# A change to a kernel

A Trainium2 kernel in raw Bass for eight cores. Each change is traced through the code before it is run; then its result is given, and at the end why.

## The inputs

From the reference program:

~~~python
kernel_name = 'mk_seq_postln_d1_jaxref_1024_cd1a77'
~~~

The reference program's inputs, by name, type and shape, before any split over the cores:

~~~text
L0_attn_x: float32 [16, 2048, 1024]
L0_attn_w_qkv: float32 [1024, 3072]
L0_attn_w_out: float32 [2048, 1024]
L0_attn_alpha: float32 [16]
L0_attn_beta: float32 [16]
L0_ffn_w_gate: int32 [3072, 1024]
L0_ffn_w_up: int32 [3072, 1024]
L0_ffn_w_down: int32 [1024, 3072]
~~~

## The kernel

This version passes the check below. Parts that the changes do not touch are left out, as marked.

~~~python
import numpy as np
import ml_dtypes
from contextlib import ExitStack
import concourse.bass as bass
import concourse.mybir as mybir
from concourse.bass_utils import run_bass_kernel_spmd
F32 = mybir.dt.float32
BF16 = mybir.dt.bfloat16
I32 = mybir.dt.int32
AF = mybir.ActivationFunctionType
OP = mybir.AluOpType
NCORE = 8
SEQ = 2
T = 2048
DM = 1024
NH = 16
ST = 512
NST = T // ST
NCH = ST // 128
NJ = DM // 128
NU = 3072 // 128
NCK = NU // 2
NPR = NJ // 2
NSG = SEQ * NST
NR = 14
NR0 = 8
NHELD = 3
W_STEPS = 2 * NJ
N_STEPS = NU
NSTEP = NSG * W_STEPS + (NSG - 1) * N_STEPS
S127_2 = float(np.float32(1.0) / (np.float32(127.0) * np.float32(127.0)))
INV_EPS = 1.0e6
CV = {
# ... lines 34 to 40 left out
PE_PRO = ("k0 q0 v0 k1 den0.0 den0.1 q1 v1 tx0 tx1 tx2 tx3 k2 hk0 den1.0 den1.1 "
# ... lines 42 to 45 left out
PE_CY = ("k0 w0 v0 w1 q0 n0.0 den0.0 n0.1 den0.1 k1 n1.0 n1.1 v1 q1 "
# ... lines 47 to 49 left out
ACT_PRO = ("ek0 eq0 ek1 rc0.0 rc0.1 eq1 ex0 ex1 ex2 ex3 ek2 rc1.0 rc1.1 xk0 "
# ... lines 51 to 55 left out
ACT_CY = ("ek0 sqa0 eq0 sqa1 rc0.0 rc0.1 ek1 sqb0 eq1 sqb1 "
# ... lines 57 to 59 left out
DVE_PRO = ("kphi0 sk0.0 sk0.1 qphi0 dr0.0 dr0.1 kv0 sv0.0 sv0.1 stc0 nu0.0 "
# ... lines 61 to 73 left out
DVE_CY = ("kphi0 sk0.0 sk0.1 z0.0 z0.1 z0.2 z0.3 kv0 sv0.0 sv0.1 z1.0 z1.1 "
# ... lines 75 to 82 left out
PE_END = ("w0 w1 n0.0 n0.1 n1.0 n1.1 g0 g1 g2 g3 g4 g5 g6 g7 g8 g9 g10 g11 "
          "g12 g13 g14 g15 g16 g17 g18 g19 g20 g21 g22 g23 f0 f1 f2 f3")
ACT_END = ("sqa0 sqa1 s0 s1 sqb0 s2 sqb1 s3 s4 s5 s6 s7 s8 s9 s10 s11 s12 s13 "
           "s14 s15 s16 s17 s18 s19 s20 s21 s22 s23 fsq0 fsq1 fsq2 fsq3")
DVE_END = ("z0.0 z0.1 z0.2 z0.3 z1.0 z1.1 nma0 z1.2 z1.3 nma1 y0 y1 r0.0 r0.1 "
# ... lines 88 to 91 left out
FROM_NEXT = ("k", "v", "q", "den", "ek", "eq", "rc", "kphi", "sk", "kv", "sv",
             "qphi", "dr", "stc", "nu", "of", "wp", "tx",
             "ex")
HELD = ("hk", "hv", "hq", "xk", "xv", "xq")
W_PARTS = {"wa": range(0, 4), "wb": range(4, 6), "wc": range(6, NJ)}
FROM_LAST = ("n", "r", "nmb", "sqb", "o")
def steps(pro, first, cyc, end):
    for cy in range(-1, NSG):
        order = pro if cy < 0 else first if cy == 0 else cyc
        for tok in (order if cy + 1 < NSG else end).split():
            kind = tok.rstrip("0123456789.")
            nums = tok[len(kind):].split(".")
            sg = cy
            if kind in FROM_NEXT:
                sg = cy + 1
            elif kind in FROM_LAST:
                sg = cy - 1
            elif kind in HELD:
                sg = 1
            if 0 <= sg < NSG:
                yield kind, sg, int(nums[0]), int(nums[-1])
def w_step(sg, h2, j):
    return (0 if sg == 0 else W_STEPS + 40 * (sg - 1)) + h2 * NJ + j
def n_step(sg, h2, m):
    return W_STEPS + 40 * sg + (W_STEPS if sg + 1 < NSG else 0) + h2 * NCK + m
def ring_source(n):
    if n < W_STEPS:
        return "w", 0, n // NJ, n % NJ
    sg, r = divmod(n - W_STEPS, 40)
    if sg + 1 < NSG:
        if r < W_STEPS:
            return "w", sg + 1, r // NJ, r % NJ
        r -= W_STEPS
    return "n", sg, r // NCK, r % NCK
def g_last(m):
    return 0
def u_last(m):
    return 0
def d_last(i):
    return 1 if i % 3 == 2 else 0
def gu_cast(kind, M):
    last = g_last if kind == "g" else u_last
    return M // NCK <= last(M % NCK)
def gu_stored(kind, M):
    last = g_last if kind == "g" else u_last
    return M // NCK == last(M % NCK)
def is_cast(n):
    kind, sg, h2, i = ring_source(n)
    return sg == 0 if kind == "w" else sg <= d_last(h2 * NCK + i)
def is_stored(n):
    kind, sg, h2, i = ring_source(n)
    return sg == (0 if kind == "w" else d_last(h2 * NCK + i))
def ring_slot(n):
    return n % NR0 if n < W_STEPS else (n - W_STEPS) % NR
def ring_last(n):
    if n < W_STEPS + NR0:
        return n - NR0
    return n - NR if n >= W_STEPS + NR else -1
def ring_next(n):
    return n + NR0 if n < W_STEPS else n + NR
def ring_loads(n):
    return 16 * sum(is_cast(k) == is_cast(n) and ring_slot(k) == ring_slot(n)
                    for k in range(n + 1))
def held(idx):
    return NPR <= idx < NPR + NHELD
def held_no(t, a):
    return 3 * a + "kvq".index(t)
def live(idx):
    return idx - min(max(idx - NPR, 0), NHELD)
def early(M):
    return 3 <= M < 6
def early_no(kind, M):
    return M - 3 + (3 if kind == "u" else 0)
def gu_before(M):
    return M - 6 if 6 <= M < 9 else M - 3
def gu_loads(kind, M):
    return 16 * sum(gu_cast(kind, k) == gu_cast(kind, M) and not early(k)
                    for k in range(M % 3, M + 1, 3))
def gu_stores(kind, M):
    return 16 * sum(gu_stored(kind, k) and not early(k)
                    for k in range(M % 3, M + 1, 3))
def ring_stores(n):
    return 16 * sum(is_stored(k) and ring_slot(k) == ring_slot(n)
                    for k in range(n + 1))
def build_nc():
    nc = bass.Bass("TRN2", target_bir_lowering=False,
                   dynamic_dma_scratch_size=8192)
    x_in = nc.dram_tensor("x", [SEQ, T, DM], F32, kind="ExternalInput").ap()
    wq_in = nc.dram_tensor("wq", [12, 128, 2048], F32,
                           kind="ExternalInput").ap()
    wo_in = nc.dram_tensor("wo", [W_STEPS, 128, 1024], F32,
                           kind="ExternalInput").ap()
    wg_in = nc.dram_tensor("wg", [NCK, 128, 2048], I32,
                           kind="ExternalInput").ap()
    wu_in = nc.dram_tensor("wu", [NCK, 128, 2048], I32,
                           kind="ExternalInput").ap()
    wd_in = nc.dram_tensor("wd", [N_STEPS, 128, 1024], I32,
                           kind="ExternalInput").ap()
    ab_in = nc.dram_tensor("ab", [1, 2 * NH], F32, kind="ExternalInput").ap()
    cv_in = nc.dram_tensor("cv", [128, 8], F32, kind="ExternalInput").ap()
    ident_in = nc.dram_tensor("ident", [128, 128], BF16,
                              kind="ExternalInput").ap()
    bones_in = nc.dram_tensor("bones", [128, 128], BF16,
                              kind="ExternalInput").ap()
    ones1_in = nc.dram_tensor("ones1", [1, 128], F32, kind="ExternalInput").ap()
    out_d = nc.dram_tensor("out", [SEQ, T, DM], F32, kind="ExternalOutput").ap()
    wq_s = nc.dram_tensor("wq_s", [12, 128, 2048], BF16, kind="Internal").ap()
    wg_s = nc.dram_tensor("wg_s", [NCK, 128, 2048], BF16, kind="Internal").ap()
    wu_s = nc.dram_tensor("wu_s", [NCK, 128, 2048], BF16, kind="Internal").ap()
    wo_s = nc.dram_tensor("wo_s", [W_STEPS, 128, 1024], BF16,
                          kind="Internal").ap()
    wd_s = nc.dram_tensor("wd_s", [N_STEPS, 128, 1024], BF16,
                          kind="Internal").ap()
    ctx = ExitStack()
    e = ctx.enter_context
    def sb(name, cols, dt, parts=128):
        return e(nc.sbuf_tensor(name, [parts, cols], dt))
    cv_sb = sb("cv_sb", 8, F32)
    bones_sb = sb("bones_sb", 128, BF16)
    ident_sb = sb("ident_sb", 128, BF16)
    ones1_sb = sb("ones1_sb", 128, F32, 1)
# ... lines 213 to 217 left out
    wq_buf = sb("wq_buf", 3 * 2048, BF16)
    wg_buf = sb("wg_buf", 3 * 2048, BF16)
    wu_buf = sb("wu_buf", 3 * 2048, BF16)
    ring = sb("ring", NR * 1024, BF16)
    xT = sb("xT", NJ * ST, BF16)
    work = sb("work", NCH * DM, F32)
    ebuf = sb("ebuf", 1024, F32)
    kphi = sb("kphi", 1024, F32)
    kvb = sb("kvb", 1024, F32)
    qb = [sb(f"qb{i}", 1024, F32) for i in range(2)]
    runs = sb("runs", 8 * ST, F32)
    denr = [sb(f"denr{i}", 1024, BF16) for i in range(2)]
    denc = [sb(f"denc{i}", 1024, F32) for i in range(2)]
    concat = sb("concat", 2 * NJ * ST, BF16)
    y1T = sb("y1T", NJ * ST, BF16)
    xy = [sb(f"xy{i}", NCH * DM, BF16) for i in range(3)]
    sgb = [sb(f"sgb{i}", ST, BF16) for i in range(4)]
    hbuf = sb("hbuf", NU * ST, BF16)
    junk = sb("junk", DM, BF16)
    stat = sb("stat", 48, F32)
    for name, (idx, val) in CV.items():
        nc.const_aps.register(F32, val, cv_sb[:, idx:idx + 1])
    A_ps = e(nc.psum_tensor("A_ps", [128, 1024], F32))
    B_ps = e(nc.psum_tensor("B_ps", [128, 1024], F32))
    C_ps = e(nc.psum_tensor("C_ps", [128, 1024], F32))
    D_ps = e(nc.psum_tensor("D_ps", [128, 1024], F32))
    def bank(c):
        return (C_ps, D_ps)[c // 2][:, (c % 2) * 512:(c % 2) * 512 + 512]
    def w_bank(sg, h2, c):
        if sg == NSG - 1 and h2 == 1:
            return f_bank(c // 2, c % 2)
        return bank(c)
    def n_bank(sg, h2, c):
        return w_bank(sg + 1, h2, c)
    def f_bank(c, h2):
        return (A_ps, B_ps, C_ps, D_ps)[c][:, h2 * 512:h2 * 512 + 512]
    def f_tile(i):
        if i < 14:
            return ring[:, i * 1024:i * 1024 + 1024]
        if i < 22:
            return runs[:, (i - 14) * 512:(i - 14) * 512 + 512].bitcast(BF16)
        return ebuf[:, (i - 22) * 512:(i - 22) * 512 + 512].bitcast(BF16)
    def ring_at(n):
        return ring[:, ring_slot(n) * 1024:ring_slot(n) * 1024 + 1024]
    def wq_home(idx, t):
        if idx == 2:
            return ring[:, NR0 * 1024 + t * 2048:NR0 * 1024 + (t + 1) * 2048]
        buf = wg_buf if idx == 0 else wu_buf if idx == 1 else wq_buf
        return buf[:, t * 2048:(t + 1) * 2048]
    def held_at(t, a):
        if a == 2:
            return wq_home(2, "kqv".index(t)).bitcast(F32)
        o = "kvq".index(t) * 2048 + a * 6144
        return hbuf[:, o:o + 2048].bitcast(F32)
    def gu_home(kind, M):
        if not early(M):
            buf = wg_buf if kind == "g" else wu_buf
            return buf[:, M % 3 * 2048:M % 3 * 2048 + 2048]
        if kind == "u" and M > 3:
            o = 6144 + (0 if M == 4 else 4096)
            return hbuf[:, o:o + 2048]
        o = (0, 4096, 6144)[M - 3] if kind == "g" else 2048
        return ring[:, o:o + 2048]
    def held_bank(n):
        if n >= 6:
            return B_ps if n == 8 else A_ps
        return (C_ps, D_ps)[n % 2]
    def t_bank(c):
        return bank(c).bitcast(BF16).rearrange("p (j t) -> p j t", j=NJ)
    def t_cols(dst, c):
        return dst.ap().rearrange("p (j t) -> p j t", j=NJ)[
            :, :, c * 128:(c + 1) * 128]
    def sem(name):
        return e(nc.semaphore(name))
    s_const = sem("s_const")
    s_x0 = [sem(f"s_x0{i}") for i in range(NCH)]
    s_xbf = [sem(f"s_xbf{i}") for i in range(NSG)]
    s_xt = sem("s_xt")
    s_yt = sem("s_yt")
    s_wq = [sem(f"s_wq{i}") for i in range(3)]
    s_wg = [sem(f"s_wg{i}") for i in range(3)]
    s_wu = [sem(f"s_wu{i}") for i in range(3)]
    s_ring = [sem(f"s_ring{i}") for i in range(NR)]
    c_wq = [sem(f"c_wq{i}") for i in range(12)]
    c_wg = [sem(f"c_wg{i}") for i in range(3)]
    c_wu = [sem(f"c_wu{i}") for i in range(3)]
    c_ring = [sem(f"c_ring{i}") for i in range(NR)]
    s_out = sem("s_out")
    s_wdl = sem("s_wdl")
    s_fin = sem("s_fin")
    st_wq = [sem(f"st_wq{i}") for i in range(12)]
    st_wg = [sem(f"st_wg{i}") for i in range(3)]
    st_wu = [sem(f"st_wu{i}") for i in range(3)]
    st_ring = [sem(f"st_ring{i}") for i in range(NR)]
    p_bc = sem("p_bc")
    p_tx = sem("p_tx")
    p_ty = sem("p_ty")
    p_k = sem("p_k")
    p_v = sem("p_v")
    p_q = sem("p_q")
    p_den = sem("p_den")
    p_held = sem("p_held")
    p_ring = sem("p_ring")
    p_g = sem("p_g")
    p_u = sem("p_u")
    p_f = sem("p_f")
    a_ex = sem("a_ex")
    a_held = sem("a_held")
    a_ey = sem("a_ey")
    a_dec = sem("a_dec")
    a_k = sem("a_k")
    a_q = sem("a_q")
    a_ln = sem("a_ln")
    a_rc = sem("a_rc")
    a_sil = sem("a_sil")
    a_sq = sem("a_sq")
    a_lnv = sem("a_lnv")
    a_rsta = sem("a_rsta")
    a_rstb = sem("a_rstb")
    v_ex = sem("v_ex")
    v_dec = sem("v_dec")
    v_dc = sem("v_dc")
    v_kphi = sem("v_kphi")
    v_kv = sem("v_kv")
    v_q = sem("v_q")
    v_scan = sem("v_scan")
    v_st = sem("v_st")
    v_dr = sem("v_dr")
    v_nu = sem("v_nu")
    v_of = sem("v_of")
    v_z = sem("v_z")
    v_add = sem("v_add")
    v_nma = sem("v_nma")
    v_nmb = sem("v_nmb")
    v_y1 = sem("v_y1")
    v_h = sem("v_h")
    v_r2 = sem("v_r2")
    v_o = sem("v_o")
    def cvap(name, parts=128):
        return cv_sb[0:parts, CV[name][0]:CV[name][0] + 1]
    def ring_landed(eng, n):
        eng.wait_ge((c_ring if is_cast(n) else s_ring)[ring_slot(n)], ring_loads(n))
    def gu_landed(eng, kind, M):
        if early(M):
            eng.wait_ge(c_wq[early_no(kind, M)], 32)
            return
        if kind == "g":
            done = c_wg if gu_cast(kind, M) else s_wg
        else:
            done = c_wu if gu_cast(kind, M) else s_wu
        eng.wait_ge(done[M % 3], gu_loads(kind, M))
    def wq_landed(eng, idx, t):
        if idx < NPR:
            eng.wait_ge(c_wq[3 * idx + t], 16)
        elif idx < 2 * NPR:
            eng.wait_ge(c_wq[9 + t], 16)
        else:
            eng.wait_ge(s_wq[t], 16 * (idx - 2 * NPR + 1))
    def wq_stored(eng, i):
        eng.wait_ge(st_wq[i], 16)
    def gu_kept(eng, kind, m):
        M = (g_last(m) if kind == "g" else u_last(m)) * NCK + m
        if early(M):
            eng.wait_ge(st_wq[early_no(kind, M)], 32)
            return
        eng.wait_ge((st_wg if kind == "g" else st_wu)[m % 3],
                    gu_stores(kind, M))
    def ring_stored(eng, n):
        if is_stored(n):
            eng.wait_ge(st_ring[ring_slot(n)], ring_stores(n))
    def wo_kept(eng, i):
        ring_stored(eng, w_step(0, i // NJ, i % NJ))
    def wd_kept(eng, i):
        ring_stored(eng, n_step(d_last(i), i // NCK, i % NCK))
    def x_t(sg):
        return xT if sg else y1T
    def two(ap):
        return ap.rearrange("p (o t) -> p o t", o=2)
    def q_twice(a, jj):
        return qb[a % 2][:, jj * 512:(jj + 1) * 512].rearrange(
            "p (o t) -> p o t", o=1).broadcast_to([128, 2, 512])
    def ks_runs(jj):
        return runs[:, jj * 2048 + 1024:jj * 2048 + 2048]
    def kv_runs(jj):
        return runs[:, jj * 2048:jj * 2048 + 1024]
    block = e(nc.Block())
    @block.sync
    def _(s):
        for dst, src in ((cv_sb, cv_in), (bones_sb, bones_in),
                         (ident_sb, ident_in), (ones1_sb, ones1_in), (ab_sb, ab_in)):
            s.dma_start(out=dst[:], in_=src).then_inc(s_const, 16)
        def store_wq(i):
            wq_landed(s, i // 3, i % 3)
            s.dma_start(out=wq_s[i], in_=wq_home(i // 3, i % 3)).then_inc(
                st_wq[i], 16)
        def store_ring(n):
            if n < NSTEP and is_stored(n):
                kind, sg, h2, i = ring_source(n)
                ring_landed(s, n)
                s.dma_start(
                    out=wo_s[h2 * NJ + i] if kind == "w" else wd_s[h2 * NCK + i],
                    in_=ring_at(n)).then_inc(st_ring[ring_slot(n)], 16)
        def x_transpose(sg):
            s.wait_ge(s_xbf[sg], 64)
            s.wait_ge(p_q, live(4 * sg))
            for c in range(NCH):
                s.dma_start(
                    out=t_cols(xT, c),
                    in_=xy[sg % 3][:, c * DM:(c + 1) * DM].rearrange(
                        "p (j f) -> p j f", j=NJ),
                    transpose=True).then_inc(s_xt, 16)
        def y1_transpose(sg):
            for c in range(NCH):
                s.wait_ge(v_y1, sg * 4 + c + 1)
                s.wait_ge(p_u, NU * sg)
                s.dma_start(
                    out=t_cols(y1T, c),
                    in_=xy[sg % 3][:, c * DM:(c + 1) * DM].rearrange(
                        "p (j f) -> p j f", j=NJ),
                    transpose=True).then_inc(s_yt, 16)
        def load_wq(idx, t):
            i = 3 * (idx % NPR) + t
            wq_stored(s, i)
            if idx == 2 * NPR:
                wq_stored(s, 9 + t)
            s.wait_ge((p_k, p_q, p_v)[t], live(idx))
            s.dma_start(out=wq_buf[:, t * 2048:(t + 1) * 2048],
                        in_=wq_s[i]).then_inc(s_wq[t], 16)
        def load_gu(M):
            sg, m = divmod(M, NCK)
            slot = M % 3
            for kind, buf, src, used, done in (
                    ("g", wg_buf, wg_s, p_g, s_wg),
                    ("u", wu_buf, wu_s, p_u, s_wu)):
                if gu_cast(kind, M):
                    continue
                gu_kept(s, kind, m)
                if gu_stored(kind, M - 3):
                    gu_kept(s, kind, (M - 3) % NCK)
                s.wait_ge(used, 2 * (M - 2))
                s.dma_start(out=buf[:, slot * 2048:(slot + 1) * 2048],
                            in_=src[m]).then_inc(done[slot], 16)
        def store_gu(kind, M):
            if M >= NSG * NCK or not gu_stored(kind, M):
                return
            st = (st_wg if kind == "g" else st_wu)[M % 3]
            if early(M):
                st = st_wq[early_no(kind, M)]
            gu_landed(s, kind, M)
            s.dma_start(out=(wg_s if kind == "g" else wu_s)[M % NCK],
                        in_=gu_home(kind, M)).then_inc(st, 16)
        def load_ring(n):
            if n >= NSTEP or is_cast(n):
                return
            kind, sg, h2, i = ring_source(n)
            i += h2 * (NJ if kind == "w" else NCK)
            if kind == "w":
                wo_kept(s, i)
            else:
                wd_kept(s, i)
            if ring_last(n) >= 0:
                s.wait_ge(p_ring, ring_last(n) + 1)
                ring_stored(s, ring_last(n))
            else:
                s.wait_ge(v_kv, NPR + NHELD)
                s.wait_ge(a_q, NPR + NHELD)
            if W_STEPS <= n < W_STEPS + NR0:
                kind2, M = (("g", 3), ("u", 3), ("g", 4), ("g", 5))[
                    (n - W_STEPS) // 2]
                s.wait_ge(p_g if kind2 == "g" else p_u, 2 * M + 2)
                gu_kept(s, kind2, M)
            s.dma_start(out=ring_at(n), in_=(wo_s if kind == "w" else wd_s)[i]
                        ).then_inc(s_ring[ring_slot(n)], 16)
        def load_f(i):
            if i == 0:
                s.wait_ge(p_ring, NSTEP)
            elif i == 14:
                s.wait_ge(v_of, 2 * NPR * NSG)
            elif i == 22:
                s.wait_ge(v_q, NPR * NSG)
            wd_kept(s, i)
            s.dma_start(out=f_tile(i), in_=wd_s[i]).then_inc(s_wdl, 16)
        def store_last(c):
            r0 = (NST - 1) * ST + c * 128
            s.wait_ge(v_o, 4 * (NSG - 1) + c + 1)
            s.dma_start(out=out_d[SEQ - 1, r0:r0 + 128, :],
                        in_=work[:, c * DM:(c + 1) * DM]).then_inc(s_fin, 16)
        for i in range(12):
            store_wq(i)
        for n in range(NR0):
            store_ring(n)
        for M in (0, 2, 1):
            store_gu("g", M)
        for M in (0, 2, 1):
            store_gu("u", M)
        for kind, sg, a, b in steps("", PE_C0, PE_CY, PE_END):
            if kind in ("k", "v", "q"):
                idx = sg * NPR + a
                if idx + 1 < NPR * NSG:
                    load_wq(idx + 1, "kqv".index(kind))
                if kind == "q" and a == NPR - 1 and sg + 1 < NSG:
                    x_transpose(sg + 1)
            elif kind == "hk":
                for n in range(NR0, NR0 + 4):
                    store_ring(n)
            elif kind == "hv":
                for n in range(NR0 + 4, 2 * NR0):
                    store_ring(n)
            elif kind == "w" and sg:
                for j in range(NJ):
                    store_ring(w_step(sg, a, j) + 6)
                    load_ring(ring_next(w_step(sg, a, j)))
            elif kind == "n":
                for m in range(6 * b, 6 * b + 6):
                    store_ring(n_step(sg, a, m) + 6)
                    load_ring(ring_next(n_step(sg, a, m)))
                if a == 0 and b == 0 and sg + 1 < NSG:
                    y1_transpose(sg + 1)
            elif kind == "g" and a % 2 == 1:
                m = a // 2
                if sg == 0 and m == 0:
                    store_gu("u", 4)
                    store_gu("g", 3)
                    store_gu("u", 3)
                elif sg == 0 and m == 1:
                    store_gu("g", 4)
                    store_gu("g", 5)
                    store_gu("u", 5)
                elif sg == 0 and (m < 5 or 8 <= m < 11):
                    store_gu("g", m + (4 if m < 5 else 1))
                    store_gu("u", m + (4 if m < 5 else 1))
                if sg == 0 and m == 6:
                    for n in range(W_STEPS, W_STEPS + NR):
                        load_ring(n)
                M = sg * NCK + m + 3
                if M < NSG * NCK:
                    load_gu(M)
                if sg == NSG - 1 and a < 16:
                    for i in range(3):
                        load_f(m * 3 + i)
            elif kind == "f":
                store_last(a)
        s.wait_ge(s_fin, 64)
    @block.gpsimd
    def _(g):
        def cast_x(sg):
            sq, st = divmod(sg, NST)
            if sg >= 3:
                g.wait_ge(v_r2, 8 * (sg - 2))
            for c in range(NCH):
                r0 = st * ST + c * 128
                g.dma_start(out=xy[sg % 3][:, c * DM:(c + 1) * DM],
                            in_=x_in[sq, r0:r0 + 128, :]).then_inc(
                                s_xbf[sg], 16)
        def cast_x0():
            for c in range(NCH):
                g.dma_start(out=xy[0][:, c * DM:(c + 1) * DM],
                            in_=x_in[0, c * 128:c * 128 + 128, :]).then_inc(
                                s_x0[c], 16)
        def cast_wq(i):
            g.dma_start(out=wq_home(i // 3, i % 3),
                        in_=wq_in[i]).then_inc(c_wq[i], 16)
        def cast_gu(kind, M):
            if M >= NSG * NCK or not gu_cast(kind, M):
                return
            slot = M % 3
            buf, src, used, done = ((wg_buf, wg_in, p_g, c_wg) if kind == "g"
                                    else (wu_buf, wu_in, p_u, c_wu))
            if M >= 3:
                g.wait_ge(used, 2 * (gu_before(M) + 1))
                if gu_stored(kind, gu_before(M)):
                    gu_kept(g, kind, gu_before(M) % NCK)
            else:
                a = 0 if kind == "g" else 1
                g.wait_ge((p_k, p_q, p_v)[M], a + 1)
                g.wait_ge(p_held, held_no("kqv"[M], a) + 1)
                wq_stored(g, 3 * a + M)
            g.dma_start(out=buf[:, slot * 2048:(slot + 1) * 2048],
                        in_=src[M % NCK]).then_inc(done[slot], 16)
        def cast_early(kind, M):
            if kind == "u" and M == 4:
                g.wait_ge(a_k, NPR + 2)
            elif kind == "u" and M == 5:
                g.wait_ge(a_q, NPR + 2)
            else:
                n = NJ + (2 if kind == "u" else (0, 4, 6)[M - 3])
                g.wait_ge(p_ring, n + 2)
                ring_stored(g, n)
                ring_stored(g, n + 1)
            g.dma_start(out=gu_home(kind, M),
                        in_=(wg_in if kind == "g" else wu_in)[M]).then_inc(
                            c_wq[early_no(kind, M)], 16)
        def cast_ring(n):
            if n >= NSTEP or not is_cast(n):
                return
            kind, sg, h2, i = ring_source(n)
            if ring_last(n) >= 0:
                g.wait_ge(p_ring, ring_last(n) + 1)
                ring_stored(g, ring_last(n))
            src = wo_in[h2 * NJ + i] if kind == "w" else wd_in[h2 * NCK + i]
            g.dma_start(out=ring_at(n), in_=src).then_inc(
                c_ring[ring_slot(n)], 16)
        def store_out(sg):
            sq, st = divmod(sg, NST)
            for c in range(NCH):
                r0 = st * ST + c * 128
                g.wait_ge(v_o, 4 * sg + c + 1)
                g.dma_start(out=out_d[sq, r0:r0 + 128, :],
                            in_=work[:, c * DM:(c + 1) * DM]).then_inc(
                                s_out, 16)
        cast_x0()
        for i in range(6):
            cast_wq(i)
        cast_x(1)
        for i in range(6, 12):
            cast_wq(i)
        for n in range(NR0):
            cast_ring(n)
        for M in (0, 2, 1):
            cast_gu("g", M)
        for M in (0, 2, 1):
            cast_gu("u", M)
        for n in range(NR0, NR0 + 6):
            cast_ring(n)
        for kind, sg, a, b in steps("", PE_C0, PE_CY, PE_END):
            if kind == "w":
                for j in range(6 if sg == 0 and a == 0 else 0, NJ):
                    cast_ring(ring_next(w_step(sg, a, j)))
                if sg == 0:
                    for early_kind, M in (("g", 3), ("u", 4), ("u", 3),
                                          ("g", 4), ("g", 5), ("u", 5)):
                        cast_early(early_kind, M)
                    cast_x(2)
            elif kind == "n":
                for m in range(6 * b, 6 * b + 6):
                    cast_ring(ring_next(n_step(sg, a, m)))
            elif kind == "g" and a % 2 == 1:
                m = a // 2
                M = sg * NCK + m + (6 if sg == 0 and m < 3 else 3)
                if sg or not 3 <= m < 6:
                    cast_gu("g", M)
                    cast_gu("u", M)
                if sg and a == 3:
                    store_out(sg - 1)
                    if sg + 2 < NSG:
                        cast_x(sg + 2)
        g.wait_ge(s_out, 64 * (NSG - 1))
    @block.tensor
    def _(t):
        t.wait_ge(v_dec, 1)
        t.wait_ge(s_const, 80)
        t.matmul(A_ps[:, 0:2 * NH], ones1_sb[:], dtmp_sb[:], start=True,
                 stop=True).then_inc(p_bc, 1)
        def qkv_group(sg, wts, ps):
            for sub in range(2):
                woff = sub * 1024
                for ki in range(NJ):
                    m = t.matmul(
                        ps[:, sub * 512:sub * 512 + 512],
                        wts[:, woff + ki * 128:woff + (ki + 1) * 128],
                        x_t(sg)[:, ki * ST:(ki + 1) * ST],
                        start=(ki == 0), stop=(ki == NJ - 1))
            return m
        def transposes(src, c, done):
            for j in range(NJ):
                m = t.transpose(t_bank(c)[:, j, :],
                                src[:, c * DM + j * 128:c * DM + j * 128 + 128],
                                ident_sb[:])
            m.then_inc(done, 1)
        def unit(kind, U, ps):
            wbuf = gu_home(kind, U // 2)
            woff = U % 2 * 1024
            for ki in range(NJ):
                m = t.matmul(
                    ps[:, U % 2 * 512:U % 2 * 512 + 512],
                    wbuf[:, woff + ki * 128:woff + (ki + 1) * 128],
                    y1T[:, ki * ST:(ki + 1) * ST],
                    start=(ki == 0), stop=(ki == NJ - 1))
            return m
# ... lines 697 to 700 left out
        for kind, sg, a, b in steps(PE_PRO, PE_C0, PE_CY, PE_END):
            idx = sg * NPR + a
            if kind == "k":
# ... lines 704 to 713 left out
                wq_landed(t, idx, 0)
                qkv_group(sg, wq_home(idx, 0), A_ps).then_inc(p_k, 1)
            elif kind == "v":
                if n_kv:
# ... lines 718 to 720 left out
                wq_landed(t, idx, 2)
                qkv_group(sg, wq_home(idx, 2), B_ps).then_inc(p_v, 1)
                n_kv = idx + 1
            elif kind == "q":
                t.wait_ge(a_k, idx + 1)
                wq_landed(t, idx, 1)
                qkv_group(sg, wq_home(idx, 1), A_ps).then_inc(p_q, 1)
            elif kind in ("hk", "hv", "hq"):
                n = held_no(kind[1], a)
                if n < 2:
                    t.wait_ge(a_ex, NCH)
# ... lines 732 to 737 left out
                else:
                    t.wait_ge(v_kv, n_kv)
                    t.wait_ge(a_ln, n_den)
                wq_landed(t, a, "kqv".index(kind[1]))
                qkv_group(sg, wq_home(a, "kqv".index(kind[1])),
                          held_bank(n)).then_inc(p_held, 1)
            elif kind == "den":
                t.wait_ge(v_dr, 2 * idx + b + 1)
# ... lines 746 to 757 left out
            elif kind == "tx":
                t.wait_ge(s_xbf[1], 64)
                t.wait_ge(v_ex, NCH)
                transposes(xy[1], a, p_tx)
            elif kind == "ty" and sg == 0:
                t.wait_ge(v_z, 8)
                t.wait_ge(v_y1, a + 1)
                transposes(xy[0], a, p_ty)
            elif kind in ("w", "wp") or kind in W_PARTS:
                h2, js = a, W_PARTS.get(kind, range(NJ))
                if kind == "wp":
# ... lines 769 to 771 left out
                for j in js:
                    n = w_step(sg, h2, j)
                    ring_landed(t, n)
                    if h2 == 0:
                        t.wait_ge(v_of, 8 * sg + j + 1)
                    for dec in range(2):
                        kt = dec * NJ + j
                        for c in range(NCH):
# ... lines 780 to 791 left out
                            m = t.matmul(
# ... lines 793 to 797 left out
                                stop=(j == NJ - 1 and dec == 1))
                    m.then_inc(p_ring, 1)
            elif kind == "n":
                for k in range(6 * b, 6 * b + 6):
                    n = n_step(sg, a, k)
                    ring_landed(t, n)
                    for half in range(2):
                        kt = 2 * k + half
                        for c in range(NCH):
# ... lines 807 to 814 left out
                            m = t.matmul(
# ... lines 816 to 819 left out
                                start=(kt == 0), stop=(kt == NU - 1))
                    m.then_inc(p_ring, 1)
            elif kind == "g":
                U = sg * NU + a
                M = U // 2
# ... lines 825 to 860 left out
    def _(s):
# ... lines 862 to 868 left out
        for kind, sg, a, b in steps(ACT_PRO, ACT_C0, ACT_CY, ACT_END):
# ... lines 870 to 879 left out
            elif kind in ("xk", "xv", "xq"):
                n = held_no(kind[1], a)
                s.wait_ge(p_held, n + 1)
                if n >= 6:
                    wq_stored(s, 6 + "kqv".index(kind[1]))
                s.activation(held_at(kind[1], a), held_bank(n)[:],
                             AF.Copy).then_inc(a_held, 1)
            elif kind == "ek":
                if held(idx):
                    s.wait_ge(a_held, held_no("k", a) + 1)
                else:
                    s.wait_ge(p_k, live(idx) + 1)
                k_from = held_at("k", a) if held(idx) else A_ps[:]
                if idx:
# ... lines 894 to 900 left out
            elif kind == "eq":
                if held(idx):
                    s.wait_ge(a_held, held_no("q", a) + 1)
                else:
                    s.wait_ge(p_q, live(idx) + 1)
                q_from = held_at("q", a) if held(idx) else A_ps[:]
                s.wait_ge(v_kphi, idx + 1)
# ... lines 908 to 961 left out
            elif kind == "s":
                U = sg * NU + a
# ... lines 964 to 970 left out
    def _(v):
# ... lines 972 to 988 left out
        def scans(sg, a, jj, src, dst, kd):
            j = 2 * a + jj
            for dec in range(2):
                sidx = j * 4 + kd * 2 + dec
                v.tensor_tensor_scan(
                    dst[:, dec * 512:(dec + 1) * 512],
                    dcols_sb[:, dec * 8 + j:dec * 8 + j + 1]
                    .broadcast_to([128, 512]),
                    src[:, jj * 512:(jj + 1) * 512],
                    0.0 if sg % NST == 0 else states_sb[:, sidx:sidx + 1],
                    OP.mult, OP.add).then_inc(v_scan, 1)
        n_add = 0
        for kind, sg, a, b in steps(DVE_PRO, DVE_C0, DVE_CY, DVE_END):
# ... lines 1002 to 1013 left out
            elif kind == "kv":
                v.wait_ge(v_kphi, idx + 1)
                if held(idx):
                    v.wait_ge(a_held, held_no("v", a) + 1)
                else:
                    v.wait_ge(p_v, live(idx) + 1)
                v.tensor_tensor(kvb[:], kphi[:],
                                held_at("v", a) if held(idx) else B_ps[:],
# ... lines 1022 to 1058 left out
            elif kind == "z":
                if b == 0:
                    v.wait_ge(p_ring, w_step(sg, a, NJ - 1) + 1)
                    if sg == 0:
                        for c in range(NCH):
                            v.wait_ge(s_x0[c], 16)
                    else:
                        v.wait_ge(s_xbf[sg], 64)
                    if sg > 1:
                        v.wait_ge(s_out, 64 * (sg - 1))
# ... lines 1069 to 1094 left out
            elif kind == "h":
                U = sg * NU + a
                v.wait_ge(a_sil, U + 1)
                v.wait_ge(p_u, U + 1)
                if sg == 0 and a == 12:
                    gu_kept(v, "u", 4)
                elif sg == 0 and a == 20:
                    gu_kept(v, "u", 5)
                v.tensor_tensor(hbuf[:, a * ST:(a + 1) * ST],
                                D_ps[:, U % 2 * 512:U % 2 * 512 + 512],
                                sgb[U % 4][:], OP.mult).then_inc(v_h, 1)
            elif kind == "r":
                v.wait_ge(p_ring, n_step(sg, a, NCK - 1) + 1)
                v.wait_ge(v_y1, 4 * min(sg + 2, NSG))
                o = b * DM + a * 512
# ... lines 1110 to 1158 left out
def _prep_weights(w_qkv, w_out, w_gate, w_up, w_down):
    def tile_kmaj(w, t):
        return (w[:, t * 128:(t + 1) * 128].reshape(NJ, 128, 128)
                .transpose(1, 0, 2).reshape(128, NJ * 128))
    wq = np.empty((12, 128, 2048), dtype=np.float32)
    for pr in range(NPR):
        for t, first in enumerate((8, 0, 16)):
            for sub in range(2):
                wq[3 * pr + t][:, sub * 1024:(sub + 1) * 1024] = tile_kmaj(
                    w_qkv, first + 2 * pr + sub)
    wo = np.empty((W_STEPS, 128, 1024), dtype=np.float32)
    for h2 in range(2):
        for j in range(NJ):
# ... lines 1172 to 1220 left out
def kernel(L0_attn_x, L0_attn_w_qkv, L0_attn_w_out, L0_attn_alpha,
           L0_attn_beta, L0_ffn_w_gate, L0_ffn_w_up, L0_ffn_w_down):
    in_maps = make_inputs(L0_attn_x, L0_attn_w_qkv, L0_attn_w_out,
                          L0_attn_alpha, L0_attn_beta, L0_ffn_w_gate,
                          L0_ffn_w_up, L0_ffn_w_down)
    nc = build_nc()
    res = run_bass_kernel_spmd(nc, in_maps, core_ids=list(range(NCORE)))
    out = np.concatenate(
        [np.asarray(r["out"], dtype=np.float32) for r in res.results], axis=0)
    return out.reshape(16, T, DM)
~~~

## The check

Each version is built for the chip and then run in the instruction-level simulator with its race detector on. The run must end, and the outputs must be finite and agree with the reference within bounds. A version can fail by a data race, a semaphore race, a deadlock, NaN or inf, wrong values, a read of memory that it has not written, or a refusal by the build. The simulator fills memory that was never written with NaN and refuses most reads of bytes that still belong to an earlier tile.

## Change 1, to the kernel above

~~~diff
--- before.py
+++ after.py
@@ -141,38 +141,44 @@
 def is_stored(n):
     kind, sg, h2, i = ring_source(n)
     return sg == (0 if kind == "w" else d_last(h2 * NCK + i))
+def in_gate(n):
+    return NJ <= n < 14
 def ring_slot(n):
-    return n % NR0 if n < W_STEPS else (n - W_STEPS) % NR
+    if in_gate(n):
+        return n
+    return n % 14 if n < W_STEPS else (n - W_STEPS) % NR
 def ring_last(n):
+    if n < W_STEPS:
+        return n - 14
     if n < W_STEPS + NR0:
-        return n - NR0
+        return 14 + n - W_STEPS if n < W_STEPS + 2 else n - W_STEPS
     return n - NR if n >= W_STEPS + NR else -1
 def ring_next(n):
-    return n + NR0 if n < W_STEPS else n + NR
+    return n + NR
 def ring_loads(n):
     return 16 * sum(is_cast(k) == is_cast(n) and ring_slot(k) == ring_slot(n)
-                    for k in range(n + 1))
+                    for k in range(n + 1) if in_gate(k) == in_gate(n))
 def held(idx):
     return NPR <= idx < NPR + NHELD
 def held_no(t, a):
     return 3 * a + "kvq".index(t)
 def live(idx):
     return idx - min(max(idx - NPR, 0), NHELD)
-def early(M):
-    return 3 <= M < 6
+def early(kind, M):
+    return M < 3 if kind == "g" else 3 <= M < 6
 def early_no(kind, M):
-    return M - 3 + (3 if kind == "u" else 0)
-def gu_before(M):
-    return M - 6 if 6 <= M < 9 else M - 3
+    return M % 3 + (3 if kind == "u" else 0)
+def gu_before(kind, M):
+    return M - 6 if kind == "u" and 6 <= M < 9 else M - 3
 def gu_loads(kind, M):
-    return 16 * sum(gu_cast(kind, k) == gu_cast(kind, M) and not early(k)
+    return 16 * sum(gu_cast(kind, k) == gu_cast(kind, M) and not early(kind, k)
                     for k in range(M % 3, M + 1, 3))
 def gu_stores(kind, M):
-    return 16 * sum(gu_stored(kind, k) and not early(k)
+    return 16 * sum(gu_stored(kind, k) and not early(kind, k)
                     for k in range(M % 3, M + 1, 3))
 def ring_stores(n):
     return 16 * sum(is_stored(k) and ring_slot(k) == ring_slot(n)
-                    for k in range(n + 1))
+                    for k in range(n + 1) if in_gate(k) == in_gate(n))
 def build_nc():
     nc = bass.Bass("TRN2", target_bir_lowering=False,
                    dynamic_dma_scratch_size=8192)
@@ -258,6 +264,8 @@
             return runs[:, (i - 14) * 512:(i - 14) * 512 + 512].bitcast(BF16)
         return ebuf[:, (i - 22) * 512:(i - 22) * 512 + 512].bitcast(BF16)
     def ring_at(n):
+        if in_gate(n):
+            return wg_buf[:, (n - NJ) * 1024:(n - NJ) * 1024 + 1024]
         return ring[:, ring_slot(n) * 1024:ring_slot(n) * 1024 + 1024]
     def wq_home(idx, t):
         if idx == 2:
@@ -270,13 +278,13 @@
         o = "kvq".index(t) * 2048 + a * 6144
         return hbuf[:, o:o + 2048].bitcast(F32)
     def gu_home(kind, M):
-        if not early(M):
+        if not early(kind, M):
             buf = wg_buf if kind == "g" else wu_buf
             return buf[:, M % 3 * 2048:M % 3 * 2048 + 2048]
         if kind == "u" and M > 3:
             o = 6144 + (0 if M == 4 else 4096)
             return hbuf[:, o:o + 2048]
-        o = (0, 4096, 6144)[M - 3] if kind == "g" else 2048
+        o = 2048 * (M + 1) if kind == "g" else 0
         return ring[:, o:o + 2048]
     def held_bank(n):
         if n >= 6:
@@ -358,7 +366,7 @@
     def ring_landed(eng, n):
         eng.wait_ge((c_ring if is_cast(n) else s_ring)[ring_slot(n)], ring_loads(n))
     def gu_landed(eng, kind, M):
-        if early(M):
+        if early(kind, M):
             eng.wait_ge(c_wq[early_no(kind, M)], 32)
             return
         if kind == "g":
@@ -377,7 +385,7 @@
         eng.wait_ge(st_wq[i], 16)
     def gu_kept(eng, kind, m):
         M = (g_last(m) if kind == "g" else u_last(m)) * NCK + m
-        if early(M):
+        if early(kind, M):
             eng.wait_ge(st_wq[early_no(kind, M)], 32)
             return
         eng.wait_ge((st_wg if kind == "g" else st_wu)[m % 3],
@@ -461,7 +469,7 @@
             if M >= NSG * NCK or not gu_stored(kind, M):
                 return
             st = (st_wg if kind == "g" else st_wu)[M % 3]
-            if early(M):
+            if early(kind, M):
                 st = st_wq[early_no(kind, M)]
             gu_landed(s, kind, M)
             s.dma_start(out=(wg_s if kind == "g" else wu_s)[M % NCK],
@@ -482,7 +490,7 @@
                 s.wait_ge(v_kv, NPR + NHELD)
                 s.wait_ge(a_q, NPR + NHELD)
             if W_STEPS <= n < W_STEPS + NR0:
-                kind2, M = (("g", 3), ("u", 3), ("g", 4), ("g", 5))[
+                kind2, M = (("u", 3), ("g", 0), ("g", 1), ("g", 2))[
                     (n - W_STEPS) // 2]
                 s.wait_ge(p_g if kind2 == "g" else p_u, 2 * M + 2)
                 gu_kept(s, kind2, M)
@@ -502,12 +510,11 @@
             s.wait_ge(v_o, 4 * (NSG - 1) + c + 1)
             s.dma_start(out=out_d[SEQ - 1, r0:r0 + 128, :],
                         in_=work[:, c * DM:(c + 1) * DM]).then_inc(s_fin, 16)
+        s.wait_ge(s_xbf[1], 64)
         for i in range(12):
             store_wq(i)
-        for n in range(NR0):
+        for n in range(14):
             store_ring(n)
-        for M in (0, 2, 1):
-            store_gu("g", M)
         for M in (0, 2, 1):
             store_gu("u", M)
         for kind, sg, a, b in steps("", PE_C0, PE_CY, PE_END):
@@ -518,11 +525,10 @@
                 if kind == "q" and a == NPR - 1 and sg + 1 < NSG:
                     x_transpose(sg + 1)
             elif kind == "hk":
-                for n in range(NR0, NR0 + 4):
+                for n in range(14, W_STEPS):
                     store_ring(n)
-            elif kind == "hv":
-                for n in range(NR0 + 4, 2 * NR0):
-                    store_ring(n)
+                for M in range(3):
+                    store_gu("g", M)
             elif kind == "w" and sg:
                 for j in range(NJ):
                     store_ring(w_step(sg, a, j) + 6)
@@ -538,11 +544,11 @@
                 if sg == 0 and m == 0:
                     store_gu("u", 4)
                     store_gu("g", 3)
+                    store_gu("g", 4)
+                elif sg == 0 and m == 1:
+                    store_gu("u", 5)
+                    store_gu("g", 5)
                     store_gu("u", 3)
-                elif sg == 0 and m == 1:
-                    store_gu("g", 4)
-                    store_gu("g", 5)
-                    store_gu("u", 5)
                 elif sg == 0 and (m < 5 or 8 <= m < 11):
                     store_gu("g", m + (4 if m < 5 else 1))
                     store_gu("u", m + (4 if m < 5 else 1))
@@ -584,14 +590,19 @@
             buf, src, used, done = ((wg_buf, wg_in, p_g, c_wg) if kind == "g"
                                     else (wu_buf, wu_in, p_u, c_wu))
             if M >= 3:
-                g.wait_ge(used, 2 * (gu_before(M) + 1))
-                if gu_stored(kind, gu_before(M)):
-                    gu_kept(g, kind, gu_before(M) % NCK)
+                if kind == "g" and M < 6:
+                    n = NJ + 2 * (M - 3)
+                    g.wait_ge(p_ring, n + 2)
+                    ring_stored(g, n)
+                    ring_stored(g, n + 1)
+                else:
+                    g.wait_ge(used, 2 * (gu_before(kind, M) + 1))
+                    if gu_stored(kind, gu_before(kind, M)):
+                        gu_kept(g, kind, gu_before(kind, M) % NCK)
             else:
-                a = 0 if kind == "g" else 1
-                g.wait_ge((p_k, p_q, p_v)[M], a + 1)
-                g.wait_ge(p_held, held_no("kqv"[M], a) + 1)
-                wq_stored(g, 3 * a + M)
+                g.wait_ge((p_k, p_q, p_v)[M], 2)
+                g.wait_ge(p_held, held_no("kqv"[M], 1) + 1)
+                wq_stored(g, 3 + M)
             g.dma_start(out=buf[:, slot * 2048:(slot + 1) * 2048],
                         in_=src[M % NCK]).then_inc(done[slot], 16)
         def cast_early(kind, M):
@@ -600,7 +611,7 @@
             elif kind == "u" and M == 5:
                 g.wait_ge(a_q, NPR + 2)
             else:
-                n = NJ + (2 if kind == "u" else (0, 4, 6)[M - 3])
+                n = 14 if kind == "u" else 2 * (M + 1)
                 g.wait_ge(p_ring, n + 2)
                 ring_stored(g, n)
                 ring_stored(g, n + 1)
@@ -611,7 +622,12 @@
             if n >= NSTEP or not is_cast(n):
                 return
             kind, sg, h2, i = ring_source(n)
-            if ring_last(n) >= 0:
+            if in_gate(n):
+                t = (n - NJ) // 2
+                g.wait_ge((p_k, p_q, p_v)[t], 1)
+                g.wait_ge(p_held, held_no("kqv"[t], 0) + 1)
+                wq_stored(g, t)
+            elif ring_last(n) >= 0:
                 g.wait_ge(p_ring, ring_last(n) + 1)
                 ring_stored(g, ring_last(n))
             src = wo_in[h2 * NJ + i] if kind == "w" else wd_in[h2 * NCK + i]
@@ -631,30 +647,37 @@
         cast_x(1)
         for i in range(6, 12):
             cast_wq(i)
-        for n in range(NR0):
+        for n in (0, 1, 2, 3, 4, 5, 6, 7, 8, 9, 12, 13, 10, 11):
             cast_ring(n)
         for M in (0, 2, 1):
-            cast_gu("g", M)
-        for M in (0, 2, 1):
             cast_gu("u", M)
-        for n in range(NR0, NR0 + 6):
+        for n in (14, 15):
             cast_ring(n)
+        for M in range(3):
+            cast_early("g", M)
         for kind, sg, a, b in steps("", PE_C0, PE_CY, PE_END):
             if kind == "w":
-                for j in range(6 if sg == 0 and a == 0 else 0, NJ):
-                    cast_ring(ring_next(w_step(sg, a, j)))
                 if sg == 0:
-                    for early_kind, M in (("g", 3), ("u", 4), ("u", 3),
-                                          ("g", 4), ("g", 5), ("u", 5)):
-                        cast_early(early_kind, M)
+                    cast_early("u", 4)
+                    for M in range(3, 6):
+                        cast_gu("g", M)
+                    cast_early("u", 3)
+                    cast_early("u", 5)
                     cast_x(2)
+                else:
+                    for j in range(NJ):
+                        cast_ring(ring_next(w_step(sg, a, j)))
             elif kind == "n":
                 for m in range(6 * b, 6 * b + 6):
                     cast_ring(ring_next(n_step(sg, a, m)))
             elif kind == "g" and a % 2 == 1:
                 m = a // 2
-                M = sg * NCK + m + (6 if sg == 0 and m < 3 else 3)
-                if sg or not 3 <= m < 6:
+                M = sg * NCK + m + 3
+                if sg == 0 and m < 3:
+                    cast_gu("u", m + 6)
+                elif sg == 0 and m < 6:
+                    cast_gu("g", M)
+                else:
                     cast_gu("g", M)
                     cast_gu("u", M)
                 if sg and a == 3:
~~~

### Trace

1. Hunks in the diff's order.
- Helpers: adds `in_gate` (n = 8..13). `ring_slot` sends n = 0..15 to n % 14, with the gate steps on slot n. `ring_last` and `ring_next` change, and `ring_loads` and `ring_stores` gain a filter `if in_gate(k) == in_gate(n)`. `early`, `early_no` and `gu_before` take or use kind.
- `ring_at` puts n = 8..13 in `wg_buf`. `gu_home` puts g 0..2 in ring slots 2..7 and u 3 in slots 0,1.
- `gu_landed`, `gu_kept`, `store_gu`: new signature only.
- `load_ring`: new table of tenants for n = 16..23.
- Sync: a wait on `s_xbf[1]`, 14 ring stores up front, g stores moved to `hk`, store order at g tokens.
- Pool: `cast_gu`, `cast_early`, `cast_ring` waits, and the preamble and `w`/`g` token order.

2. Gate steps in `wg_buf`: is the earlier tenant gone? wq idx 0 lives at `wq_home(0, t)`, the same 2048 columns as gate pair t. For n = 8, t = 0: `p_k >= 1`, `p_held >= 1`, `wq_stored(g, 0)`. For n = 12, t = 2: `p_v >= 1`, `p_held >= 2`. For n = 10, t = 1: `p_q >= 1`, `p_held >= 3`. The issue order 8,9,12,13,10,11 follows p_held 1,2,3. Both readers of idx 0 (segment 0 and the held pass) and the store are covered.

3. g 3..5 after the gate steps: `n = NJ + 2 * (M - 3)` gives 8, 10, 12, which sit at `wg_buf` columns 0, 2048, 4096, and g 3..5 use slots 0, 1, 2 there. The waits are `p_ring >= n + 2` and `ring_stored` on n and n+1. `ring_stores(8)` = 16, the first increment of `st_ring[8]`. This closes. `gu_loads("g", 3)` leaves out early g 0, so 16 is the first value of `c_wg[0]`, correct.

4. Early g 0..2: n = 2, 4, 6 with `p_ring >= 4, 6, 8` and stores of n, n+1. `gu_home` columns 2048, 4096, 6144 are slots 2,3, 4,5 and 6,7, the same bytes. They count on `c_wq[0..2]` to 32, after the first 16 from `cast_wq`. u 3..5 count on `c_wq[3..5]`. u 3 at slots 0,1 waits for p_ring 16 and the stores of 14 and 15. These close.

5. `load_ring` for n = 16..23: slots 0..7. Table: 16,17 behind u 3 (`p_u >= 8`), 18,19 behind g 0 (`p_g >= 2`), 20,21 behind g 1, 22,23 behind g 2, each with `gu_kept`. `ring_last(16)` = 14 and `ring_last(18)` = 2. Slots match. n = 24..29 return -1 and wait on `v_kv` and `a_q` for the held data in slots 8..13. This closes.

6. Could the added sync waits deadlock? `s_xbf[1]` is raised by `cast_x(1)`, which Pool issues after six unconditional casts, so that closes. Stores of n = 10, 11 need p_held 3, which PE reaches without ring data in the printed prologue start. At `hk`, sync now needs g 2 landed, hence p_ring 8. The old `hv` store of n = 15 also needed p_ring 8, at a later token. PE_C0 is left out, so the position cannot be checked; nothing printed shows a cycle.

7. Counters of the shared semaphores: does the filter agree with where the increments go? `cast_ring` increments `c_ring[ring_slot(n)]`, and for gate n, `ring_slot` returns n itself. So casts of n = 8..13 each add 16 to `c_ring[8..13]`. These are the same semaphores that ordinary steps in ring slots 8..13 use; there are only NR = 14 of them.

8. First ordinary cast step in slot 8. n = 24 is a segment 1 `w` step, not cast, so it counts on `s_ring[8]`. n = 38: 38 - 16 = 22, 22 % 14 = 8. `ring_source(38)`: r = 22, minus 16 is 6, so ("n", 0, 0, 6), and `is_cast` is true as 0 <= d_last(6) = 0. `ring_loads(38)` runs over k with slot 8 and cast: k = 8 and k = 38, but the filter drops k = 8. Result: 16. The true total after n = 38 lands is 32.

9. So `ring_landed(t, 38)` waits `c_ring[8] >= 16`, which the cast of n = 8 satisfied long before. Is another edge present? Pool issues the cast of 38 from `cast_ring(ring_next(24))` at the `w1` token of segment 1, after `p_ring >= 25`. That edge runs from PE to Pool only. PE goes on through steps 25..37 and then reads slot 8. Steps 32..37 wait on slots 2..7: `ring_loads(32)` counts k = 2 and 32, giving 32, correct for its own slot. The semaphores of steps 32..37 do not show that 38 landed; the Trainium skill's page "DMA: Bandwidth & Descriptors" says DMAs are not ordered except by their completion semaphore. The printed PE waits hold none for 38.

10. The other reader: on sync, `store_ring(n_step(0, 0, 0) + 6)` is `store_ring(38)`. `is_stored(38)` holds since sg = 0 = d_last(6). Its `ring_landed(s, 38)` is the same stale 16, then a DMA reads `ring_at(38)`. No edge comes from the cast's completion, so the cast write and this store read overlap unordered. Steps 39..43 (slots 9..13) repeat it.

11. Stores: `ring_stores(38)` also filters n = 8 and gives 16, but `st_ring[8]` already holds 16 from the store of n = 8. Reuse of slot 8 by n = 52 through `ring_stored` is therefore unguarded against the store of 38, a second missing edge. Slots 0..7 are unaffected: k = 0 and 14 share slot 0, both are outside the gate and both are counted.

12. Is it a semaphore race rather than a data race? The 16 is always met by n = 8 alone, since n = 38 is cast only after `p_ring >= 25`, so which increment meets the wait is not in doubt. What goes wrong is the unordered write and reads of ring slot 8. Stale weights, with wrong values, could follow, but the race detector meets the missing edge first.

13. Weighing: the moved buffers and early tiles close; the hidden PE_C0 order is the only deadlock doubt. The count for n = 38..43 is short by 16 on every schedule, leaving Pool's cast DMA into ring slots 8..13 unordered with PE's matmul weight reads and sync's store. The expected failure is a data race.

Verdict before the run: it fails with a data race (chance of passing: 4 in 100).

### Result

The version failed with a data race.

~~~text
RaceCondition: Single-core race (core 0)
READ(ring) without proper synchronization with prior op WRITE(ring) that updates c_ring8 to 32, but this READ only waited on c_ring8 >= 16. Both are SDMA packets (numbered per (queue, engine) ring, over the whole run, in the order their producers registered them): prior is packets on SWDGE queue 0 (qPoolDynamic) engines 0,1,2,3,4,5,6,7,8,9,10,11,12,13,14,15 (#70 on engine 0); current is packets on HWDGE queue of SP (qSPDynamicHW) engines 0,1,2,3,4,5,6,7,8,9,10,11,12,13,14,15 (#93 on engine 0): different DMA queues, and nothing but a waited semaphore orders packets across queues. Remedy: wait t [cut]
Prior Instruction I-2061 :  PL DMACopy out=[dt.bfloat16@ring_set+8192:[[14336, 128], [1, 1024]]] in=[dt.int32@wd_set+786432:[[1024, 128], [1, 1024]]] queue=qPoolDynamic mode=Copy oob_is_err=True cce_op=AluOpType.bypass single_packet=False ant_dge_precooked=False  update:S[c_ring8]+=16
Current Instruction I-294 :  SP DMACopy out=[dt.bfloat16@wd_s_set+786432:[[1024, 128], [1, 1024]]] in=[dt.bfloat16@ring_set+8192:[[14336, 128], [1, 1024]]] queue=qSPDynamicHW mode=Copy oob_is_err=True cce_op=AluOpType.bypass single_packet=False ant_dge_precooked=True  update:S[st_ring8]+=16
~~~

## Trying a fix

Steps 8 to 11 found this fault: c_ring8 reaches 32 with the cast of n = 38, while sync's store waited for 16. A repair must count n = 8..13 in both ring_loads and ring_stores, since both semaphore arrays are shared; store waits for 38..43 carry the same slip.

~~~diff
--- before.py
+++ after.py
@@ -158,5 +158,5 @@
 def ring_loads(n):
     return 16 * sum(is_cast(k) == is_cast(n) and ring_slot(k) == ring_slot(n)
-                    for k in range(n + 1) if in_gate(k) == in_gate(n))
+                    for k in range(n + 1))
 def held(idx):
     return NPR <= idx < NPR + NHELD
@@ -179,5 +179,5 @@
 def ring_stores(n):
     return 16 * sum(is_stored(k) and ring_slot(k) == ring_slot(n)
-                    for k in range(n + 1) if in_gate(k) == in_gate(n))
+                    for k in range(n + 1))
 def build_nc():
     nc = bass.Bass("TRN2", target_bir_lowering=False,
~~~

ring_loads(38) and ring_stores(38) become 32, matching their semaphores. Gate steps still count 16, and the uncast step 24 still counts 16 on s_ring8. Slots 0 to 7 do not change. No buffer or wait is added, and each larger count has a matching DMA. The remaining risk is a later race or deadlock that the first message hid, in the moved buffers or the left-out token order; the printed waits there close. Chance of passing: 88 in 100.

The patched version passed the check.

The run confirms that counting the gate steps in both helpers passes; the patched version was not run on a chip. It cures the fault and gives up no part of the change. No run tested the `ring_stores` hunk alone, so its need rests on the code. "store waits for 38..43 carry the same slip" is false for 40 and 43: `d_last(8)` and `d_last(11)` are 1, so segment 0 does not store them.

## Why change 1 failed

The deciding rule is in the message: "nothing but a waited semaphore orders packets across queues". Before the change the landing wait for step 38 was sound: the counts had no filter, and no step before 38 raised `c_ring[8]` or `st_ring[8]`.

A chip would be exposed too: SP could store the previous tenant's bytes into `wd_s`.

The trace in hindsight. The forecast was right. Steps 8 and 10 decided it: a landing wait one increment short, with SP's store as the reader.

Step 10 is false in "Steps 39..43 (slots 9..13) repeat it" as said of the store: only 39, 41 and 42 repeat the store in segment 0; the short landing wait does hold for all five.

Step 6 is false in "six unconditional casts": four from `cast_x0` and six `cast_wq` make ten. The printed prologue start also does not show `p_held` 3: its tokens hold only `hk0`, which makes `p_held` 1, and no `hv0` or `hq0` is printed. The deadlock doubt rested on the left-out `PE_C0`; the patched version settles it for the simulator.

Step 11's short `ring_stores` count follows from the code. No run reported it, and the patched version no longer has it.

To carry over. When a change moves some loads to another buffer but counts them on semaphores that other loads also use, check that every cumulative wait target still counts their increments: the count must follow the semaphore, not the buffer.
